# A change to a kernel

A Trainium2 kernel in raw Bass. Each change is traced through the code before it is run; then its result is given, and at the end why.

## The inputs

From the reference program:

~~~python
kernel_name = 'mk_vit_tower_d1_tok_img768_r4_30b605'
~~~

The reference program's inputs, by name, type and shape:

~~~text
x: float32 [64, 3, 128, 128]
L0_tok_Wq: float32 [64, 768, 192]
L0_tok_bq: float32 [64, 192]
L0_tok_Wk: float32 [64, 768, 192]
L0_tok_bk: float32 [64, 192]
L0_tok_Wv: float32 [64, 768, 192]
L0_tok_bv: float32 [64, 192]
L0_tok_ln_g: float32 [192]
L0_tok_ln_b: float32 [192]
L0_tok_p1_w: float32 [768, 192]
L0_tok_p1_b: float32 [192]
L0_tok_w0: float32 [192, 768]
L0_tok_b0: float32 [768]
L0_tok_w1: float32 [768, 768]
L0_tok_b1: float32 [768]
L0_tok_w2: float32 [768, 768]
L0_tok_b2: float32 [768]
L0_tok_w3: float32 [768, 768]
L0_tok_b3: float32 [768]
L0_tok_w4: float32 [768, 192]
L0_tok_b4: float32 [192]
L0_tok_p2_w: float32 [192, 192]
L0_tok_p2_b: float32 [192]
L0_attn_ln_in_g: float32 [192]
L0_attn_ln_in_b: float32 [192]
L0_attn_Wk: float32 [768, 192]
L0_attn_Wv: float32 [768, 192]
L0_attn_Wq: float32 [768, 192]
L0_attn_km_w1: float32 [48, 192]
L0_attn_km_b1: float32 [48]
L0_attn_km_w2: float32 [768, 48]
L0_attn_km_b2: float32 [768]
L0_attn_vm_w1: float32 [48, 192]
L0_attn_vm_b1: float32 [48]
L0_attn_vm_w2: float32 [768, 48]
L0_attn_vm_b2: float32 [768]
L0_attn_qm_w1: float32 [48, 192]
L0_attn_qm_b1: float32 [48]
L0_attn_qm_w2: float32 [768, 48]
L0_attn_qm_b2: float32 [768]
L0_attn_lnk_g: float32 [64]
L0_attn_lnk_b: float32 [64]
L0_attn_lnv_g: float32 [64]
L0_attn_lnv_b: float32 [64]
L0_attn_lnq_g: float32 [64]
L0_attn_lnq_b: float32 [64]
L0_attn_Wo: float32 [192, 768]
L0_attn_lr_scale: float32 [12]
L0_attn_Wg: float32 [192, 192]
L0_attn_bg: float32 [192]
L0_ffn_W1: float32 [128, 192]
L0_ffn_b1: float32 [128]
L0_ffn_W2: float32 [192, 128]
L0_ffn_b2: float32 [192]
L0_ffn_Wo: float32 [192, 192]
L0_ffn_bo: float32 [192]
L0_ffn_gamma: float32 [192]
L0_ffn_beta: float32 [192]
~~~

## The kernel

This version passes the check below. Parts that the changes do not touch are left out, as marked.

~~~python
import concourse.bass as bass
from concourse import mybir
from contextlib import ExitStack
F32 = mybir.dt.float32
F32R = mybir.dt.float32r
ALU = mybir.AluOpType
ACT = mybir.ActivationFunctionType
AX = mybir.AxisListType.X
P = 128
BATCH = 64
NPATCH = 64
INF = 768
CH = INF // P
ATT = 192
HALF = ATT // 2
HID = 768
HC = HID // P
PAIRS = NPATCH // 2
TILES = BATCH // 2
HEADS = 12
HD = 64
KD = HEADS * HD
ALL = 3 * KD
GROUPS = ALL // HD
MOD = ATT // 4
R2 = ATT - P
AUG = R2 + MOD + 1
INNER = 128
BLK = 16
NBLK = P // BLK
SEQ = 64
BPS = SEQ // BLK
HH = HEADS // 2
BLK_PITCH = BLK * SEQ + BLK
HEAD_PITCH = NBLK * BLK_PITCH
EPS = 1e-5
NORM_AT = 500
MOD_PAIR = R2 + MOD
PIECE_BANK = (0, 1, 0, 7, 7, 7)
PIECES = [(0, 512, 0), (512, 256, 0), (768, 256, 1), (1024, 512, 1), (1536, 512, 2), (2048, 256, 2)]
SIGNALS = """
 first_in0 first_in1 first_in2 chain_in1 chain_in2 last_in par_in cw_in bt_mm bt_copied bt_ready eff_mm eff_ready ffn_mm ffn_cols ffn_ready lr_exp
# ... lines 43 to 59 left out
        self.half = it + (u - off) // 2
# ... lines 61 to 75 left out
def build(nc, d, out):
    with ExitStack() as ctx:
        def sb(name, shape, dt=F32):
            return ctx.enter_context(nc.sbuf_tensor(name, shape, dt))
        S = {n: ctx.enter_context(nc.semaphore(n)) for n in SIGNALS}
        PS = ctx.enter_context(nc.psum_tensor("PS", [P, 8, 512], F32))
        n_dram = nc.dram_tensor("n_scratch", (HEADS * HEAD_PITCH,), F32, kind="Internal").ap()
        i_dram = nc.dram_tensor("i_scratch", (HEADS, NBLK, BLK, BLK), F32, kind="Internal").ap()
        h_dram = nc.dram_tensor("h_scratch", (BATCH, NPATCH, ATT), F32, kind="Internal").ap()
        cst = sb("cst", [P, 2 * P + 3 * SEQ + 2])
        ident = cst[:, 0:P]
# ... lines 87 to 91 left out
        lnin_g1, lnin_g2, lnin_b1, lnin_b2 = [vecs[:, i:i + 1] for i in range(4)]
        lnk_g, lnk_b, lnq_g, lnq_b = [vecs[:, i:i + 1] for i in range(4, 8)]
        ffn_b1 = vecs[:, 8:9]
# ... lines 95 to 99 left out
        ffn_bias = sb("ffn_bias", [P, ATT])
# ... lines 101 to 115 left out
        ffn1a = sb("ffn1a", [P, INNER])
        ffn1b = sb("ffn1b", [R2, INNER])
        ffn_w2 = sb("ffn_w2", [HALF, 2, INNER])
        ffn_wo = sb("ffn_wo", [HALF, 2, ATT])
        ffn2 = sb("ffn2", [INNER, ATT])
# ... lines 121 to 185 left out
        x_aug = part("second", P, 4, P)
        xg1 = part("second", P, P)
        xg2 = part("second", R2 + 1, P)
# ... lines 189 to 217 left out
        y2 = part("second", P, ATT)
        y2T1 = part("second", P, P)
        y2T2 = part("second", R2, P)
        f1 = part("second", P, P)
        f2 = part("second", P, ATT)
# ... lines 223 to 227 left out
        def settled(engine):
            engine.nop(nofuse=True)
        def need(engine, signal, count):
            if count > 0:
                engine.wait_ge(S[signal], count)
        def upto(n, per=1, part=None):
            return min(per * n + (per if part is None else part), per * TILES)
        def live(n):
            return 0 <= n < TILES
        @block.sync
        def _(sp):
# ... lines 239 to 315 left out
            def load_h(dst, signal, n):
                sp.dma_start(dst[n % 2][:, :], h_tiles[n]).then_inc(S[f"{signal}{n % 2}"], 16)
            def store_result(m):
                sp.wait_ge(S["res_ready"], m + 1)
                settled(sp)
                sp.dma_start(out_tiles[m], res[m % 2][:, :]).then_inc(S[f"out{m % 2}"], 16)
# ... lines 322 to 344 left out
                sp.dma_start(blocks[:, :, :], diagonal).then_inc(S["gather_done"], 16)
            load_h(hp, "hp_in", 0)
            load_h(hp, "hp_in", 1)
            for s in range(TILES + 5):
                x, j, k, m = s, s - 2, s - 3, s - 5
                if live(k):
                    scatter_inverse(k)
                    need(sp, "h2_ready", k - 1)
                    settled(sp)
                    load_h(hr, "hr_in", k)
                if live(x + 2):
                    need(sp, "x_ready", x + 1)
                    settled(sp)
                    load_h(hp, "hp_in", x + 2)
                if live(j):
                    gather_blocks(j)
                if live(m):
                    store_result(m)
            sp.wait_ge(S["out0"], TILES // 2 * 16)
            sp.wait_ge(S["out1"], TILES // 2 * 16)
            settled(sp)
        @block.tensor
        def _(pe):
            def mm(dst, lhsT, rhs, first=True, last=True):
                return nc.tensor.matmul(dst, lhsT, rhs, start=first, stop=last)
# ... lines 370 to 495 left out
                for i in range(HH):
                    last = mm(PS[:, (2, 3, 5)[i // 2], i % 2 * ATT:(i % 2 + 1) * ATT], spread[:, :], wo[:, i, :])
                last.then_inc(S["fold_mm"], 1)
            def turn_x(x, j):
                pe.wait_ge(S["xh_ready"], x + 1)
                need(pe, "norm_copied", upto(j, 2))
                need(pe, "mod_ready", 3 * x)
                for k, src in enumerate((xh, xn)):
                    nc.tensor.transpose(PS[:, 6, 2 * k * P:2 * k * P + P], src[:, 0:P], ident)
                    last = nc.tensor.transpose(PS[0:R2, 6, 2 * k * P + P:2 * k * P + 2 * P], src[:, P:ATT], ident)
                last.then_inc(S["xT_mm"], 1)
            def modifier(x):
                pe.wait_ge(S["xlin_copied"], 2 * x + 2)
                pe.wait_ge(S["xgate_copied"], 2 * x + 2)
                for part, (w, rows) in enumerate(((mod1a, P), (mod1b, R2))):
                    for i, (first, cols) in enumerate(((0, slice(0, MOD_PAIR)), (R2, slice(MOD_PAIR, MOD_PAIR + MOD)))):
                        last = nc.tensor.matmul(PS[first:MOD_PAIR, 6, i * P:(i + 1) * P], w[:, cols],
                                                x_aug[0:rows, part, :], start=part == 0 and i == 0, stop=part == 1,
                                                skip_group_check=True)
                last.then_inc(S["mod_mm"], 1)
            def gates(x):
                pe.wait_ge(S["xgate_copied"], 2 * x + 2)
                need(pe, "at_ready", upto(x - 2, 4))
                need(pe, "n_ready", upto(x - 2, 4))
                mm(PS[:, 4, 0:ATT], xg1[:, :], gate_a[:, :], True, False)
                mm(PS[:, 4, 0:ATT], xg2[:, :], gate_b[:, :], False, True).then_inc(S["gate_mm"], 1)
            def project(t, pieces):
                for i in pieces:
                    col, width, m = PIECES[i]
                    if i == 0:
                        pe.wait_ge(S["xr_ready"], t + 1)
                        need(pe, "c_ready", upto(t - 3, 2))
                    if i == 1:
                        need(pe, "outT_ready", upto(t - 3, 2))
                    if i == 2:
                        pe.wait_ge(S["raw_ready"], 6 * t + 1)
                    if i == 3:
                        need(pe, "gated_ready", upto(t - 3))
                    if i in (4, 5):
                        pe.wait_ge(S["raw_ready"], 6 * t + i)
                    dst = PS[:, PIECE_BANK[i], 0:width]
                    n = 0
                    for k, parts in ((0, P), (1, AUG)):
# ... lines 539 to 543 left out
            def turn_kq(j):
# ... lines 545 to 547 left out
                need(pe, "at_ready", 4 * j)
                need(pe, "n_ready", 4 * j)
                need(pe, "z_ready", upto(j - 2, 2))
                need(pe, "y2T_ready", upto(j - 3, 2))
                need(pe, "f1_ready", upto(j - 3))
                need(pe, "gate_ready", upto(j + 1))
                for m, i, bank, at in [(0, i, 2, i) for i in range(4)] + [(1, i, 4, i) for i in range(4)]\
                        + [(0, 4, 3, 0), (0, 5, 3, 1), (1, 4, 3, 2), (1, 5, 3, 3)]:
                    last = nc.tensor.transpose(PS[:, bank, at * P:(at + 1) * P], kq[:, m * KD + i * P:m * KD + (i + 1) * P], ident)
                    if at == 3:
                        last.then_inc(S["kqT_mm"], 1)
            def key_norms(j):
                pe.wait_ge(S["ksq_ready"], j + 1)
                need(pe, "mod_ready", upto(j + 1, 3))
                need(pe, "f2_ready", upto(j - 3))
                settled(pe)
                for i in range(HH):
                    for e in range(2):
                        tokens = slice(64 * e, 64 * e + 64)
                        for odd, bank in enumerate((6, 7)):
                            rows = slice(64 * odd, 64 * odd + 64)
                            last = mm(PS[tokens, bank, NORM_AT + i:NORM_AT + i + 1], ksq[rows, i, tokens], head_ones[rows, odd:odd + 1])
                last.then_inc(S["norm_mm"], 1)
            def grams(j, half):
                if half == 0:
                    pe.wait_ge(S["kqT_ready"], 4 * j + 4)
                    need(pe, "outT_ready", upto(j - 2, 2))
                settled(pe)
                for i in (range(4), range(4, 6))[half]:
                    for odd, e, first, count in ((0, 0, 0, 2), (1, 1, 0, 1), (0, 1, 0, 2), (1, 0, 0, 1), (1, 1, 1, 1), (1, 0, 1, 1)):
# ... lines 578 to 604 left out
            def cols_of(src):
                return lambda rows, h: src[rows, h * HD:(h + 1) * HD]
            def form_e(k):
                pe.wait_ge(S["scatter_done"], (k + 1) * NBLK * 16)
                pe.wait_ge(S["n_ready"], 4 * k + 4)
                need(pe, "raw_ready", upto(k + 2, 6, 3))
                need(pe, "outT_ready", upto(k - 1, 2))
                across(in_f, nmat[k % 2], lambda rows, h: dT[rows, h, :], True).then_inc(S["f_mm"], 1)
            def start_y(k):
                pe.wait_ge(S["rscale_ready"], k + 1)
                pe.wait_ge(S["et_ready"], 2 * k + 2)
                across(in_a, dT, cols_of(rhs[k % 2]), False).then_inc(S["y_mm"], 1)
            def first_order(k, i):
                pe.wait_ge(S["y_ready"], 2 * k + i + 1)
                along(i, in_a, cols_of(y), False, False).then_inc(S["a1_mm"], 1)
            def second_order(k, i):
                pe.wait_ge(S["c1_ready"], 2 * k + i + 1)
                if i == 0:
                    need(pe, "at_ready", upto(k + 1, 4))
                    need(pe, "n_ready", upto(k + 1, 4))
                along(i, in_z, cols_of(c1), True, True).then_inc(S["z_mm"], 1)
            def third_order(k, i):
                pe.wait_ge(S["z_ready"], 2 * k + i + 1)
                along(i, in_a, cols_of(z), False, True).then_inc(S["a2_mm"], 1)
            def read_out(k):
                pe.wait_ge(S["c_ready"], 2 * k + 2)
                settled(pe)
                for h in range(HEADS):
                    odd = h % 2
                    for e in range(2):
# ... lines 635 to 638 left out
                last.then_inc(S["out_mm"], 1)
            def weigh_out(l):
                pe.wait_ge(S["outT_ready"], 2 * l + 2)
                need(pe, "raw_ready", upto(l + 2, 6))
                need(pe, "f2_ready", l)
                need(pe, "norm_copied", upto(l + 2, 2))
                for i in range(HH):
                    last = mm(PS[:, 7, 0:ATT], outT[:, i, :], wo[:, i, :], i == 0, i == HH - 1)
                last.then_inc(S["wo_mm"], 1)
            def turn_y2(l):
                pe.wait_ge(S["y2_ready"], l + 1)
                need(pe, "at_ready", upto(l + 2, 4))
                need(pe, "n_ready", upto(l + 2, 4))
                nc.tensor.transpose(PS[:, 3, 0:P], y2[:, 0:P], ident)
                nc.tensor.transpose(PS[0:R2, 3, P:2 * P], y2[:, P:ATT], ident).then_inc(S["y2T_mm"], 1)
            def ffn_first(l):
                pe.wait_ge(S["y2T_ready"], 2 * l + 2)
                mm(PS[:, 3, 2 * P:3 * P], ffn1a[:, :], y2T1[:, :], True, False)
                mm(PS[:, 3, 2 * P:3 * P], ffn1b[:, :], y2T2[:, :], False, True).then_inc(S["f1_mm"], 1)
            def ffn_second(l):
                pe.wait_ge(S["f1_ready"], l + 1)
                need(pe, "raw_ready", upto(l + 3, 6))
                mm(PS[:, 7, 0:ATT], f1[:, :], ffn2[:, :]).then_inc(S["f2_mm"], 1)
            for s in range(TILES + 5):
                x, t, j, k, l, m = s, s - 1, s - 2, s - 3, s - 4, s - 5
                if live(j):
                    turn_kq(j)
                if live(m):
                    ffn_second(m)
                if live(l):
                    read_out(l)
                if live(t):
                    project(t, range(0, 1))
                if live(j):
                    key_norms(j)
                    grams(j, 0)
                    grams(j, 1)
                if live(l):
                    weigh_out(l)
                if live(t):
                    project(t, range(1, 3))
                if live(x):
                    turn_x(x, j)
                if live(t):
                    project(t, range(3, 4))
                if live(k):
                    form_e(k)
                if live(x):
                    modifier(x)
                if live(k):
                    start_y(k)
                if live(t):
                    project(t, range(4, 5))
                if live(k):
                    first_order(k, 0)
                    first_order(k, 1)
                if live(t):
                    project(t, range(5, 6))
                if live(k):
                    second_order(k, 0)
                    second_order(k, 1)
                if live(x):
                    gates(x)
                if live(l):
                    turn_y2(l)
                if live(k):
                    third_order(k, 0)
                    third_order(k, 1)
                if live(l):
                    ffn_first(l)
                if s == 1:
                    spread_shift()
        @block.scalar
        def _(act):
# ... lines 713 to 779 left out
                act.activation(ksq[:, :, :], kqT[:, :, 0, :], ACT.Square).then_inc(S["ksq_ready"], 1)
            def take_piece(t, i):
                col, width, m = PIECES[i]
                act.wait_ge(S["piece_mm"], 6 * t + i + 1)
                if i == 0:
                    need(act, "kq_ready", 2 * t)
                    need(act, "sq_ready", 3 * t)
                if i == 4:
                    need(act, "vs_ready", t)
                act.activation(raw[:, col:col + width], PS[:, PIECE_BANK[i], 0:width], ACT.Copy).then_inc(S["raw_ready"], 1)
            def squares(t, m):
                act.wait_ge(S["raw_ready"], 6 * t + 2 * m + 2)
                need(act, "ssq_ready", 3 * (t - 1) + m + 1)
                act.activation(sq[:, m * KD:(m + 1) * KD], raw[:, m * KD:(m + 1) * KD], ACT.Square, scale=HD ** -0.5).then_inc(S["sq_ready"], 1)
            def copy_x(x):
                act.wait_ge(S["xT_mm"], x + 1)
                need(act, "xr_ready", x)
                need(act, "gate_mm", x)
                act.activation(x_aug[:, 0, :], PS[:, 6, 0:P], ACT.Identity, scale=lnin_g1, bias=lnin_b1).then_inc(S["xlin_copied"], 1)
                act.activation(x_aug[0:R2, 1:4, :], PS[0:R2, 6, P:2 * P].unsqueeze(1).to_broadcast([R2, 3, P]), ACT.Identity,
                               scale=vecs[0:R2, 9:10], bias=vecs[0:R2, 10:11]).then_inc(S["xlin_copied"], 1)
                act.activation(xg1[:, :], PS[:, 6, 2 * P:3 * P], ACT.Copy).then_inc(S["xgate_copied"], 1)
                act.activation(xg2[0:R2, :], PS[0:R2, 6, 3 * P:4 * P], ACT.Copy).then_inc(S["xgate_copied"], 1)
            def gelu(x):
                act.wait_ge(S["mod_mm"], x + 1)
                rows = slice(R2, R2 + MOD)
                for m, (at, i) in enumerate(((slice(0, MOD), 0), (rows, 0), (rows, 1))):
                    act.activation(x_aug[rows, 1 + m, :], PS[at, 6, i * P:(i + 1) * P], ACT.Gelu,
                                   bias=mod_bias[at, i:i + 1]).then_inc(S["mod_ready"], 1)
            def odd_heads(buf, i):
                return buf.rearrange("p (g o d) -> p g o d", o=2, d=HD)[:, :, i, :]
            def in_bank(bank):
                return PS[:, bank, 0:HH * HD].rearrange("p (g d) -> p g d", d=HD)
            def take_y(k, i):
                act.wait_ge(S["y_mm"], k + 1)
                need(act, "a1_mm", 2 * k)
                act.activation(odd_heads(y, i), in_bank((0, 1)[i]), ACT.Copy).then_inc(S["y_ready"], 1)
            def take_c1(k, i):
                act.wait_ge(S["a1_mm"], 2 * k + i + 1)
                need(act, "z_mm", 2 * k)
                act.activation(odd_heads(c1, i), in_bank((0, 1)[i]), ACT.Copy).then_inc(S["c1_ready"], 1)
            def take_z(k, i):
                act.wait_ge(S["z_mm"], 2 * k + i + 1)
                need(act, "a2_mm", 2 * k)
                act.activation(odd_heads(z, i), in_bank((5, 2)[i]), ACT.Copy).then_inc(S["z_ready"], 1)
            def take_c(k, i):
                act.wait_ge(S["a2_mm"], 2 * k + i + 1)
                need(act, "out_mm", k)
                act.activation(odd_heads(c, i), in_bank((0, 1)[i]), ACT.Copy).then_inc(S["c_ready"], 1)
            def copy_y2(l):
                act.wait_ge(S["y2T_mm"], l + 1)
                need(act, "f1_mm", l)
                act.activation(y2T1[:, :], PS[:, 3, 0:P], ACT.Copy).then_inc(S["y2T_ready"], 1)
                act.activation(y2T2[:, :], PS[0:R2, 3, P:2 * P], ACT.Copy).then_inc(S["y2T_ready"], 1)
            def relu(l):
                act.wait_ge(S["f1_mm"], l + 1)
                need(act, "f2_mm", l)
                act.activation(f1[:, :], PS[:, 3, 2 * P:3 * P], ACT.Relu, bias=ffn_b1).then_inc(S["f1_ready"], 1)
            def high_part(x):
                act.wait_ge(S["mod_ready"], 3 * x + 3)
                act.wait_ge(S["xlin_copied"], 2 * x + 2)
                need(act, "piece_mm", 6 * (x - 1))
                need(act, "xr_ready", x - 1)
                act.activation(xr_hi[x % 2][:, :, :], x_aug[:, :, :], ACT.Copy).then_inc(S["xr_hi"], 1)
# ... lines 844 to 851 left out
            def open_gate(x):
                act.wait_ge(S["gate_mm"], x + 1)
                need(act, "gated_ready", x - 3)
                act.activation(gate[x % 4][:, :], PS[:, 4, 0:ATT], ACT.Tanh, scale=0.5).then_inc(S["gate_ready"], 1)
            def mean_square(l):
                act.wait_ge(S["f2_ready"], l + 1)
                need(act, "f_eps", l)
                act.activation(fsq[:, :], f2[:, :], ACT.Square, scale=float(ATT) ** -0.5, accum_out=tr[:, 2:3])\
                   .then_inc(S["fsq_ready"], 1)
            for s in range(TILES + 5):
                x, t, j, k, l, m = s, s - 1, s - 2, s - 3, s - 4, s - 5
                if live(j):
                    affine_kq(j)
                    key_squares(j)
                if live(l):
                    turned_out(l)
                if live(t):
                    take_piece(t, 0)
                if live(j):
                    scale_v(j)
                if live(t):
                    take_piece(t, 1)
                    squares(t, 0)
                    take_piece(t, 2)
                if live(m):
                    mean_square(m)
                if live(x):
                    copy_x(x)
                if live(t):
                    take_piece(t, 3)
                    squares(t, 1)
                if live(x):
                    gelu(x)
                    high_part(x)
                if live(k):
                    take_y(k, 0)
                    take_y(k, 1)
                if live(t):
                    take_piece(t, 4)
                if live(k):
                    take_c1(k, 0)
                    take_c1(k, 1)
                if live(t):
                    take_piece(t, 5)
                    squares(t, 2)
                if live(k):
                    take_z(k, 0)
                    take_z(k, 1)
                if live(x):
                    open_gate(x)
                if live(l):
                    copy_y2(l)
                if live(k):
                    take_c(k, 0)
                    take_c(k, 1)
                if live(l):
                    relu(l)
        @block.gpsimd
        def _(pool):
            for i, value in enumerate((-0.5, 0.5, -1.0, EPS, 1.0 / HD, 1e-6)):
# ... lines 912 to 960 left out
            def shifted_residual(l):
                pool.wait_ge(S["h2_ready"], l + 1)
                need(pool, "res_ready", l)
                pool.tensor_tensor(h2b[:, :], h2[:, :], beta[:, :], ALU.add).then_inc(S["h2b_ready"], 1)
# ... lines 965 to 982 left out
                pool.tensor_tensor(rs[:, cols], rs_var[:, cols], root[:, cols], ALU.pow).then_inc(S["rs_ready"], 1)
            for s in range(-1, TILES + 5):
                x, t, j, l, m = s, s - 1, s - 2, s - 4, s - 5
                if live(x + 1):
                    input_rstds(x + 1)
                if live(j):
                    key_lengths(j)
                    scaled_mask(j)
                if live(l):
                    residual_rstd(l)
                if live(t):
                    head_rstds(t, 0)
                if live(m):
                    output_rstd(m)
                if live(t):
                    head_rstds(t, 1)
                    head_rstds(t, 2)
                if live(l):
                    shifted_residual(l)
        @block.vector
        def _(dve):
            dve.wait_ge(S["par_in"], 20 * 16)
# ... lines 1005 to 1182 left out
            def moments(t, m):
                dve.wait_ge(S["sq_ready"], 3 * t + m + 1)
                need(dve, "rs_var", 3 * (t - 1) + m + 1)
                dve.tensor_reduce(ssq[:, m * HEADS:(m + 1) * HEADS], sq.rearrange("p (g d) -> p g d", d=HD)
                                  [:, m * HEADS:(m + 1) * HEADS, :], AX, ALU.add).then_inc(S["ssq_ready"], 1)
# ... lines 1188 to 1194 left out
            def take_e(k, i):
                dve.wait_ge(S["f_mm"], k + 1)
                need(dve, "a2_mm", 2 * k)
                dve.tensor_tensor(eT[:, i:HEADS:2, :], PS[:, i, 0:HH * SEQ].rearrange("p (h t) -> p h t", h=HH),
                                  mask_e.unsqueeze(1).to_broadcast([P, HH, SEQ]), ALU.mult).then_inc(S["et_ready"], 1)
            def gate_and_add(l):
                dve.wait_ge(S["wo_mm"], l + 1)
                dve.wait_ge(S["gate_ready"], l + 1)
                dve.scalar_tensor_tensor(out=gated[:, :], in0=gate[l % 4][:, :], scalar=1.0, in1=PS[:, 7, 0:ATT],
                                         op0=ALU.add, op1=ALU.mult).then_inc(S["gated_ready"], 1)
                dve.wait_ge(S["gated_ready"], l + 1)
                dve.wait_ge(S[f"hr_in{l % 2}"], (l // 2 + 1) * 16)
                need(dve, "h2b_ready", l)
                dve.tensor_tensor(h2[:, :], gated[:, :], hr[l % 2][:, :], ALU.add).then_inc(S["h2_ready"], 1)
# ... lines 1209 to 1214 left out
            def norm_h2(l):
                dve.wait_ge(S["t_rstd"], l + 1)
                dve.wait_ge(S["tvar_ready"], l + 1)
                need(dve, "y2T_mm", l)
                dve.tensor_scalar(y2[:, :], h2[:, :], tvar[:, 0:1], tr[:, 1:2], ALU.subtract, ALU.mult).then_inc(S["y2_ready"], 1)
# ... lines 1220 to 1229 left out
                                      mask_a.unsqueeze(1).to_broadcast([P, (4, 2)[half], SEQ]), ALU.mult).then_inc(S["at_ready"], 1)
            def take_n(j, half):
                dve.wait_ge(S["ns_ready"], j + 1)
                need(dve, "n_stored", 32 * (j - 1))
                need(dve, "f_mm", j - 1)
                for odd in range(2):
                    dve.tensor_tensor(nmat[j % 2][:, heads_of(odd, half), :], gram_half(odd, half, 0),
                                      nscale[:, heads_of(odd, half), :], ALU.mult).then_inc(S["n_ready"], 1)
            def take_norm(j):
                dve.wait_ge(S["norm_mm"], j + 1)
                need(dve, "n1", j)
                for odd, bank in enumerate((6, 7)):
                    dve.tensor_copy(norm[:, 0, odd:HEADS:2], PS[:, bank, NORM_AT:NORM_AT + HH]).then_inc(S["norm_copied"], 1)
            def inverse_norms(j):
                dve.wait_ge(S["n1"], j + 1)
# ... lines 1245 to 1281 left out
                dve.tensor_tensor(xr_lo[x % 2][:, :, :], x_aug[:, :, :], xr_hi[x % 2][:, :, :].bitcast(F32), ALU.subtract).then_inc(S["xr_ready"], 1)
            def ffn_out(l):
                dve.wait_ge(S["f2_mm"], l + 1)
                need(dve, "fsq_ready", l)
                need(dve, "fg_ready", l)
                dve.tensor_tensor(f2[:, :], PS[:, 7, 0:ATT], ffn_bias[:, :], ALU.add).then_inc(S["f2_ready"], 1)
            def result(m):
                dve.wait_ge(S["f2_ready"], m + 1)
                dve.wait_ge(S["f_rstd"], m + 1)
# ... lines 1291 to 1296 left out
                dve.tensor_tensor(res[m % 2][:, :], fg[:, :], h2b[:, :], ALU.add).then_inc(S["res_ready"], 1)
            for s in range(-1, TILES + 5):
                x, t, j, k, l, m = s, s - 1, s - 2, s - 3, s - 4, s - 5
                if live(m):
                    ffn_out(m)
                if live(x + 1):
                    moments_h(x + 1)
                if live(j):
                    take_norm(j)
                    take_a(j, 0)
                    take_a(j, 1)
                    inverse_norms(j)
                if live(l):
                    gate_and_add(l)
                if live(j):
                    take_n(j, 0)
                    take_n(j, 1)
                if live(k):
                    take_e(k, 0)
                    take_e(k, 1)
                if live(t):
                    moments(t, 0)
                    moments(t, 1)
                if live(l):
                    norm_h2(l)
                if live(x):
                    low_part(x)
                if live(j):
                    right_side(j)
                if live(x + 1):
                    normalise(x + 1)
                if live(m):
                    result(m)
                if live(t):
                    scale(t, 0)
                    scale(t, 1)
                    moments(t, 2)
                if live(j):
                    invert_small(j)
                    join(j, 4, 3).then_inc(S["sub_step"], 1)
                    join(j, 8, 5).then_inc(S["d_ready"], 1)
                if s == 1:
                    fold_weights()
def host_layout(i):
    import numpy as np
# ... lines 1342 to 1392 left out
def kernel(**inputs):
# ... lines 1394 to 1398 left out
    d = {k[3:]: nc.dram_tensor(k, v.shape, mybir.dt.from_np(v.dtype), kind="ExternalInput").ap() for k, v in arrays.items()}
    out = nc.dram_tensor("out", (BATCH, NPATCH, ATT), F32, kind="ExternalOutput").ap()
# ... lines 1401 to 1403 left out
~~~

## The check

Each version is built for the chip and then run in the instruction-level simulator with its race detector on. The run must end, and the outputs must be finite and agree with the reference within bounds. A version can fail by a data race, a semaphore race, a deadlock, NaN or inf, wrong values, a read of memory that it has not written, or a refusal by the build. The simulator fills memory that was never written with NaN and refuses most reads of bytes that still belong to an earlier tile.

## Change 1, to the kernel above

~~~diff
--- before.py
+++ after.py
@@ -36,7 +36,9 @@
 EPS = 1e-5
 NORM_AT = 500
 MOD_PAIR = R2 + MOD
-PIECE_BANK = (0, 1, 0, 7, 7, 7)
+PIECE_BANK = (4, 7, 6, 0, 0, 1)
+PIECE_NTH = (3, 1, 4, 2, 5, 6)
+RAW_NTH = (2, 1, 4, 3, 5, 6)
 PIECES = [(0, 512, 0), (512, 256, 0), (768, 256, 1), (1024, 512, 1), (1536, 512, 2), (2048, 256, 2)]
 SIGNALS = """
  first_in0 first_in1 first_in2 chain_in1 chain_in2 last_in par_in cw_in bt_mm bt_copied bt_ready eff_mm eff_ready ffn_mm ffn_cols ffn_ready lr_exp
@@ -345,10 +347,13 @@
                 sp.dma_start(blocks[:, :, :], diagonal).then_inc(S["gather_done"], 16)
             load_h(hp, "hp_in", 0)
             load_h(hp, "hp_in", 1)
-            for s in range(TILES + 5):
-                x, j, k, m = s, s - 2, s - 3, s - 5
+            for s in range(TILES + 6):
+                x, j, k, done = s, s - 2, s - 3, s - 6
                 if live(k):
                     scatter_inverse(k)
+                if live(j):
+                    gather_blocks(j)
+                if live(k):
                     need(sp, "h2_ready", k - 1)
                     settled(sp)
                     load_h(hr, "hr_in", k)
@@ -356,10 +361,8 @@
                     need(sp, "x_ready", x + 1)
                     settled(sp)
                     load_h(hp, "hp_in", x + 2)
-                if live(j):
-                    gather_blocks(j)
-                if live(m):
-                    store_result(m)
+                if live(done):
+                    store_result(done)
             sp.wait_ge(S["out0"], TILES // 2 * 16)
             sp.wait_ge(S["out1"], TILES // 2 * 16)
             settled(sp)
@@ -496,20 +499,20 @@
                 for i in range(HH):
                     last = mm(PS[:, (2, 3, 5)[i // 2], i % 2 * ATT:(i % 2 + 1) * ATT], spread[:, :], wo[:, i, :])
                 last.then_inc(S["fold_mm"], 1)
-            def turn_x(x, j):
+            def turn_x(x):
                 pe.wait_ge(S["xh_ready"], x + 1)
-                need(pe, "norm_copied", upto(j, 2))
-                need(pe, "mod_ready", 3 * x)
+                need(pe, "outT_ready", upto(x - 4, 2))
                 for k, src in enumerate((xh, xn)):
-                    nc.tensor.transpose(PS[:, 6, 2 * k * P:2 * k * P + P], src[:, 0:P], ident)
-                    last = nc.tensor.transpose(PS[0:R2, 6, 2 * k * P + P:2 * k * P + 2 * P], src[:, P:ATT], ident)
+                    nc.tensor.transpose(PS[:, 1, 2 * k * P:2 * k * P + P], src[:, 0:P], ident)
+                    last = nc.tensor.transpose(PS[0:R2, 1, 2 * k * P + P:2 * k * P + 2 * P], src[:, P:ATT], ident)
                 last.then_inc(S["xT_mm"], 1)
             def modifier(x):
                 pe.wait_ge(S["xlin_copied"], 2 * x + 2)
                 pe.wait_ge(S["xgate_copied"], 2 * x + 2)
+                need(pe, "gated_ready", upto(x - 4))
                 for part, (w, rows) in enumerate(((mod1a, P), (mod1b, R2))):
                     for i, (first, cols) in enumerate(((0, slice(0, MOD_PAIR)), (R2, slice(MOD_PAIR, MOD_PAIR + MOD)))):
-                        last = nc.tensor.matmul(PS[first:MOD_PAIR, 6, i * P:(i + 1) * P], w[:, cols],
+                        last = nc.tensor.matmul(PS[first:MOD_PAIR, 7, i * P:(i + 1) * P], w[:, cols],
                                                 x_aug[0:rows, part, :], start=part == 0 and i == 0, stop=part == 1,
                                                 skip_group_check=True)
                 last.then_inc(S["mod_mm"], 1)
@@ -522,17 +525,21 @@
             def project(t, pieces):
                 for i in pieces:
                     col, width, m = PIECES[i]
+                    if i == 1:
+                        pe.wait_ge(S["xr_ready"], t + 1)
+                        pe.wait_ge(S["mod_ready"], 3 * t + 3)
+                    if i == 3:
+                        need(pe, "c_ready", upto(t - 3, 2))
                     if i == 0:
-                        pe.wait_ge(S["xr_ready"], t + 1)
-                        need(pe, "c_ready", upto(t - 3, 2))
-                    if i == 1:
+                        need(pe, "kqT_ready", upto(t - 1, 4))
+                    if i == 2:
+                        need(pe, "norm_copied", upto(t - 1, 2))
+                    if i == 4:
+                        pe.wait_ge(S["raw_ready"], 6 * t + RAW_NTH[3])
+                    if i == 5:
                         need(pe, "outT_ready", upto(t - 3, 2))
-                    if i == 2:
-                        pe.wait_ge(S["raw_ready"], 6 * t + 1)
-                    if i == 3:
-                        need(pe, "gated_ready", upto(t - 3))
-                    if i in (4, 5):
-                        pe.wait_ge(S["raw_ready"], 6 * t + i)
+                        pe.wait_ge(S["xlin_copied"], upto(t + 1, 2))
+                        pe.wait_ge(S["xgate_copied"], upto(t + 1, 2))
                     dst = PS[:, PIECE_BANK[i], 0:width]
                     n = 0
                     for k, parts in ((0, P), (1, AUG)):
@@ -548,8 +555,6 @@
                 need(pe, "at_ready", 4 * j)
                 need(pe, "n_ready", 4 * j)
                 need(pe, "z_ready", upto(j - 2, 2))
-                need(pe, "y2T_ready", upto(j - 3, 2))
-                need(pe, "f1_ready", upto(j - 3))
                 need(pe, "gate_ready", upto(j + 1))
                 for m, i, bank, at in [(0, i, 2, i) for i in range(4)] + [(1, i, 4, i) for i in range(4)]\
                         + [(0, 4, 3, 0), (0, 5, 3, 1), (1, 4, 3, 2), (1, 5, 3, 3)]:
@@ -558,19 +563,20 @@
                         last.then_inc(S["kqT_mm"], 1)
             def key_norms(j):
                 pe.wait_ge(S["ksq_ready"], j + 1)
-                need(pe, "mod_ready", upto(j + 1, 3))
-                need(pe, "f2_ready", upto(j - 3))
+                need(pe, "f1_ready", upto(j - 3))
                 settled(pe)
                 for i in range(HH):
                     for e in range(2):
                         tokens = slice(64 * e, 64 * e + 64)
-                        for odd, bank in enumerate((6, 7)):
+                        for odd, bank in enumerate((6, 3)):
                             rows = slice(64 * odd, 64 * odd + 64)
                             last = mm(PS[tokens, bank, NORM_AT + i:NORM_AT + i + 1], ksq[rows, i, tokens], head_ones[rows, odd:odd + 1])
                 last.then_inc(S["norm_mm"], 1)
             def grams(j, half):
                 if half == 0:
                     pe.wait_ge(S["kqT_ready"], 4 * j + 4)
+                    pe.wait_ge(S["norm_copied"], 2 * j + 2)
+                    need(pe, "raw_ready", upto(j + 1, 6, RAW_NTH[0]))
                     need(pe, "outT_ready", upto(j - 2, 2))
                 settled(pe)
                 for i in (range(4), range(4, 6))[half]:
@@ -607,7 +613,7 @@
             def form_e(k):
                 pe.wait_ge(S["scatter_done"], (k + 1) * NBLK * 16)
                 pe.wait_ge(S["n_ready"], 4 * k + 4)
-                need(pe, "raw_ready", upto(k + 2, 6, 3))
+                need(pe, "raw_ready", upto(k + 2, 6))
                 need(pe, "outT_ready", upto(k - 1, 2))
                 across(in_f, nmat[k % 2], lambda rows, h: dT[rows, h, :], True).then_inc(S["f_mm"], 1)
             def start_y(k):
@@ -622,12 +628,14 @@
                 if i == 0:
                     need(pe, "at_ready", upto(k + 1, 4))
                     need(pe, "n_ready", upto(k + 1, 4))
+                    need(pe, "f2_ready", upto(k - 2))
                 along(i, in_z, cols_of(c1), True, True).then_inc(S["z_mm"], 1)
             def third_order(k, i):
                 pe.wait_ge(S["z_ready"], 2 * k + i + 1)
                 along(i, in_a, cols_of(z), False, True).then_inc(S["a2_mm"], 1)
             def read_out(k):
                 pe.wait_ge(S["c_ready"], 2 * k + 2)
+                need(pe, "f2_ready", upto(k - 2))
                 settled(pe)
                 for h in range(HEADS):
                     odd = h % 2
@@ -639,73 +647,71 @@
                 last.then_inc(S["out_mm"], 1)
             def weigh_out(l):
                 pe.wait_ge(S["outT_ready"], 2 * l + 2)
-                need(pe, "raw_ready", upto(l + 2, 6))
-                need(pe, "f2_ready", l)
-                need(pe, "norm_copied", upto(l + 2, 2))
+                need(pe, "raw_ready", upto(l + 3, 6, RAW_NTH[1]))
                 for i in range(HH):
                     last = mm(PS[:, 7, 0:ATT], outT[:, i, :], wo[:, i, :], i == 0, i == HH - 1)
                 last.then_inc(S["wo_mm"], 1)
             def turn_y2(l):
                 pe.wait_ge(S["y2_ready"], l + 1)
-                need(pe, "at_ready", upto(l + 2, 4))
-                need(pe, "n_ready", upto(l + 2, 4))
-                nc.tensor.transpose(PS[:, 3, 0:P], y2[:, 0:P], ident)
-                nc.tensor.transpose(PS[0:R2, 3, P:2 * P], y2[:, P:ATT], ident).then_inc(S["y2T_mm"], 1)
+                need(pe, "norm_copied", upto(l + 2, 2))
+                need(pe, "raw_ready", upto(l + 3, 6, RAW_NTH[2]))
+                nc.tensor.transpose(PS[:, 6, 0:P], y2[:, 0:P], ident)
+                nc.tensor.transpose(PS[0:R2, 6, P:2 * P], y2[:, P:ATT], ident).then_inc(S["y2T_mm"], 1)
             def ffn_first(l):
                 pe.wait_ge(S["y2T_ready"], 2 * l + 2)
-                mm(PS[:, 3, 2 * P:3 * P], ffn1a[:, :], y2T1[:, :], True, False)
-                mm(PS[:, 3, 2 * P:3 * P], ffn1b[:, :], y2T2[:, :], False, True).then_inc(S["f1_mm"], 1)
-            def ffn_second(l):
-                pe.wait_ge(S["f1_ready"], l + 1)
-                need(pe, "raw_ready", upto(l + 3, 6))
-                mm(PS[:, 7, 0:ATT], f1[:, :], ffn2[:, :]).then_inc(S["f2_mm"], 1)
+                mm(PS[:, 6, 2 * P:3 * P], ffn1a[:, :], y2T1[:, :], True, False)
+                mm(PS[:, 6, 2 * P:3 * P], ffn1b[:, :], y2T2[:, :], False, True).then_inc(S["f1_mm"], 1)
+            def ffn_second(m):
+                pe.wait_ge(S["f1_ready"], m + 1)
+                need(pe, "at_ready", upto(m + 3, 4))
+                need(pe, "n_ready", upto(m + 3, 4))
+                need(pe, "outT_ready", upto(m + 1, 2))
+                mm(PS[:, 5, 0:ATT], f1[:, :], ffn2[:, :]).then_inc(S["f2_mm"], 1)
             for s in range(TILES + 5):
                 x, t, j, k, l, m = s, s - 1, s - 2, s - 3, s - 4, s - 5
+                if live(l):
+                    third_order(l, 1)
                 if live(j):
                     turn_kq(j)
+                if live(t):
+                    project(t, (1,))
+                if live(l):
+                    read_out(l)
+                if live(t):
+                    project(t, (3, 0))
+                if live(j):
+                    key_norms(j)
+                if live(l):
+                    weigh_out(l)
+                if live(t):
+                    project(t, (2,))
+                if live(x):
+                    turn_x(x)
+                if live(j):
+                    grams(j, 0)
+                    grams(j, 1)
+                if live(t):
+                    project(t, (4, 5))
+                if live(x):
+                    modifier(x)
+                if live(l):
+                    turn_y2(l)
+                if live(k):
+                    form_e(k)
                 if live(m):
                     ffn_second(m)
                 if live(l):
-                    read_out(l)
-                if live(t):
-                    project(t, range(0, 1))
-                if live(j):
-                    key_norms(j)
-                    grams(j, 0)
-                    grams(j, 1)
-                if live(l):
-                    weigh_out(l)
-                if live(t):
-                    project(t, range(1, 3))
-                if live(x):
-                    turn_x(x, j)
-                if live(t):
-                    project(t, range(3, 4))
-                if live(k):
-                    form_e(k)
-                if live(x):
-                    modifier(x)
+                    ffn_first(l)
                 if live(k):
                     start_y(k)
-                if live(t):
-                    project(t, range(4, 5))
+                if live(x):
+                    gates(x)
                 if live(k):
                     first_order(k, 0)
                     first_order(k, 1)
-                if live(t):
-                    project(t, range(5, 6))
-                if live(k):
                     second_order(k, 0)
                     second_order(k, 1)
-                if live(x):
-                    gates(x)
-                if live(l):
-                    turn_y2(l)
-                if live(k):
                     third_order(k, 0)
-                    third_order(k, 1)
-                if live(l):
-                    ffn_first(l)
                 if s == 1:
                     spread_shift()
         @block.scalar
@@ -780,12 +786,16 @@
                 act.activation(ksq[:, :, :], kqT[:, :, 0, :], ACT.Square).then_inc(S["ksq_ready"], 1)
             def take_piece(t, i):
                 col, width, m = PIECES[i]
-                act.wait_ge(S["piece_mm"], 6 * t + i + 1)
-                if i == 0:
+                act.wait_ge(S["piece_mm"], 6 * t + PIECE_NTH[i])
+                if i == 1:
+                    need(act, "kq_ready", 2 * t - 1)
+                    need(act, "sq_ready", 3 * t - 2)
+                if i == 3:
                     need(act, "kq_ready", 2 * t)
-                    need(act, "sq_ready", 3 * t)
+                    need(act, "sq_ready", 3 * t - 1)
                 if i == 4:
                     need(act, "vs_ready", t)
+                    need(act, "sq_ready", 3 * t)
                 act.activation(raw[:, col:col + width], PS[:, PIECE_BANK[i], 0:width], ACT.Copy).then_inc(S["raw_ready"], 1)
             def squares(t, m):
                 act.wait_ge(S["raw_ready"], 6 * t + 2 * m + 2)
@@ -795,16 +805,16 @@
                 act.wait_ge(S["xT_mm"], x + 1)
                 need(act, "xr_ready", x)
                 need(act, "gate_mm", x)
-                act.activation(x_aug[:, 0, :], PS[:, 6, 0:P], ACT.Identity, scale=lnin_g1, bias=lnin_b1).then_inc(S["xlin_copied"], 1)
-                act.activation(x_aug[0:R2, 1:4, :], PS[0:R2, 6, P:2 * P].unsqueeze(1).to_broadcast([R2, 3, P]), ACT.Identity,
+                act.activation(x_aug[:, 0, :], PS[:, 1, 0:P], ACT.Identity, scale=lnin_g1, bias=lnin_b1).then_inc(S["xlin_copied"], 1)
+                act.activation(x_aug[0:R2, 1:4, :], PS[0:R2, 1, P:2 * P].unsqueeze(1).to_broadcast([R2, 3, P]), ACT.Identity,
                                scale=vecs[0:R2, 9:10], bias=vecs[0:R2, 10:11]).then_inc(S["xlin_copied"], 1)
-                act.activation(xg1[:, :], PS[:, 6, 2 * P:3 * P], ACT.Copy).then_inc(S["xgate_copied"], 1)
-                act.activation(xg2[0:R2, :], PS[0:R2, 6, 3 * P:4 * P], ACT.Copy).then_inc(S["xgate_copied"], 1)
+                act.activation(xg1[:, :], PS[:, 1, 2 * P:3 * P], ACT.Copy).then_inc(S["xgate_copied"], 1)
+                act.activation(xg2[0:R2, :], PS[0:R2, 1, 3 * P:4 * P], ACT.Copy).then_inc(S["xgate_copied"], 1)
             def gelu(x):
                 act.wait_ge(S["mod_mm"], x + 1)
                 rows = slice(R2, R2 + MOD)
                 for m, (at, i) in enumerate(((slice(0, MOD), 0), (rows, 0), (rows, 1))):
-                    act.activation(x_aug[rows, 1 + m, :], PS[at, 6, i * P:(i + 1) * P], ACT.Gelu,
+                    act.activation(x_aug[rows, 1 + m, :], PS[at, 7, i * P:(i + 1) * P], ACT.Gelu,
                                    bias=mod_bias[at, i:i + 1]).then_inc(S["mod_ready"], 1)
             def odd_heads(buf, i):
                 return buf.rearrange("p (g o d) -> p g o d", o=2, d=HD)[:, :, i, :]
@@ -829,12 +839,12 @@
             def copy_y2(l):
                 act.wait_ge(S["y2T_mm"], l + 1)
                 need(act, "f1_mm", l)
-                act.activation(y2T1[:, :], PS[:, 3, 0:P], ACT.Copy).then_inc(S["y2T_ready"], 1)
-                act.activation(y2T2[:, :], PS[0:R2, 3, P:2 * P], ACT.Copy).then_inc(S["y2T_ready"], 1)
+                act.activation(y2T1[:, :], PS[:, 6, 0:P], ACT.Copy).then_inc(S["y2T_ready"], 1)
+                act.activation(y2T2[:, :], PS[0:R2, 6, P:2 * P], ACT.Copy).then_inc(S["y2T_ready"], 1)
             def relu(l):
                 act.wait_ge(S["f1_mm"], l + 1)
                 need(act, "f2_mm", l)
-                act.activation(f1[:, :], PS[:, 3, 2 * P:3 * P], ACT.Relu, bias=ffn_b1).then_inc(S["f1_ready"], 1)
+                act.activation(f1[:, :], PS[:, 6, 2 * P:3 * P], ACT.Relu, bias=ffn_b1).then_inc(S["f1_ready"], 1)
             def high_part(x):
                 act.wait_ge(S["mod_ready"], 3 * x + 3)
                 act.wait_ge(S["xlin_copied"], 2 * x + 2)
@@ -862,50 +872,49 @@
                 x, t, j, k, l, m = s, s - 1, s - 2, s - 3, s - 4, s - 5
                 if live(j):
                     affine_kq(j)
+                if live(t):
+                    take_piece(t, 1)
+                if live(j):
                     key_squares(j)
                 if live(l):
                     turned_out(l)
                 if live(t):
                     take_piece(t, 0)
+                    squares(t, 0)
+                    take_piece(t, 3)
                 if live(j):
                     scale_v(j)
-                if live(t):
-                    take_piece(t, 1)
-                    squares(t, 0)
-                    take_piece(t, 2)
-                if live(m):
-                    mean_square(m)
                 if live(x):
                     copy_x(x)
                 if live(t):
-                    take_piece(t, 3)
+                    take_piece(t, 2)
+                    take_piece(t, 4)
+                    take_piece(t, 5)
                     squares(t, 1)
+                if live(l):
+                    copy_y2(l)
+                if live(t):
+                    squares(t, 2)
                 if live(x):
                     gelu(x)
                     high_part(x)
                 if live(k):
                     take_y(k, 0)
                     take_y(k, 1)
-                if live(t):
-                    take_piece(t, 4)
+                if live(m):
+                    mean_square(m)
+                if live(x):
+                    open_gate(x)
                 if live(k):
                     take_c1(k, 0)
                     take_c1(k, 1)
-                if live(t):
-                    take_piece(t, 5)
-                    squares(t, 2)
-                if live(k):
                     take_z(k, 0)
                     take_z(k, 1)
-                if live(x):
-                    open_gate(x)
                 if live(l):
-                    copy_y2(l)
+                    relu(l)
                 if live(k):
                     take_c(k, 0)
                     take_c(k, 1)
-                if live(l):
-                    relu(l)
         @block.gpsimd
         def _(pool):
             for i, value in enumerate((-0.5, 0.5, -1.0, EPS, 1.0 / HD, 1e-6)):
@@ -983,22 +992,22 @@
                 pool.tensor_tensor(rs[:, cols], rs_var[:, cols], root[:, cols], ALU.pow).then_inc(S["rs_ready"], 1)
             for s in range(-1, TILES + 5):
                 x, t, j, l, m = s, s - 1, s - 2, s - 4, s - 5
-                if live(x + 1):
-                    input_rstds(x + 1)
                 if live(j):
                     key_lengths(j)
+                if live(m):
+                    shifted_residual(m)
+                if live(j):
                     scaled_mask(j)
                 if live(l):
                     residual_rstd(l)
                 if live(t):
                     head_rstds(t, 0)
+                    head_rstds(t, 1)
+                    head_rstds(t, 2)
+                if live(x + 1):
+                    input_rstds(x + 1)
                 if live(m):
                     output_rstd(m)
-                if live(t):
-                    head_rstds(t, 1)
-                    head_rstds(t, 2)
-                if live(l):
-                    shifted_residual(l)
         @block.vector
         def _(dve):
             dve.wait_ge(S["par_in"], 20 * 16)
@@ -1197,11 +1206,12 @@
                 need(dve, "a2_mm", 2 * k)
                 dve.tensor_tensor(eT[:, i:HEADS:2, :], PS[:, i, 0:HH * SEQ].rearrange("p (h t) -> p h t", h=HH),
                                   mask_e.unsqueeze(1).to_broadcast([P, HH, SEQ]), ALU.mult).then_inc(S["et_ready"], 1)
-            def gate_and_add(l):
+            def gate_out(l):
                 dve.wait_ge(S["wo_mm"], l + 1)
                 dve.wait_ge(S["gate_ready"], l + 1)
                 dve.scalar_tensor_tensor(out=gated[:, :], in0=gate[l % 4][:, :], scalar=1.0, in1=PS[:, 7, 0:ATT],
                                          op0=ALU.add, op1=ALU.mult).then_inc(S["gated_ready"], 1)
+            def add_residual(l):
                 dve.wait_ge(S["gated_ready"], l + 1)
                 dve.wait_ge(S[f"hr_in{l % 2}"], (l // 2 + 1) * 16)
                 need(dve, "h2b_ready", l)
@@ -1230,6 +1240,7 @@
                                       mask_a.unsqueeze(1).to_broadcast([P, (4, 2)[half], SEQ]), ALU.mult).then_inc(S["at_ready"], 1)
             def take_n(j, half):
                 dve.wait_ge(S["ns_ready"], j + 1)
+                dve.wait_ge(S["ga_mm"], 2 * j + half + 1)
                 need(dve, "n_stored", 32 * (j - 1))
                 need(dve, "f_mm", j - 1)
                 for odd in range(2):
@@ -1238,7 +1249,7 @@
             def take_norm(j):
                 dve.wait_ge(S["norm_mm"], j + 1)
                 need(dve, "n1", j)
-                for odd, bank in enumerate((6, 7)):
+                for odd, bank in enumerate((6, 3)):
                     dve.tensor_copy(norm[:, 0, odd:HEADS:2], PS[:, bank, NORM_AT:NORM_AT + HH]).then_inc(S["norm_copied"], 1)
             def inverse_norms(j):
                 dve.wait_ge(S["n1"], j + 1)
@@ -1284,7 +1295,7 @@
                 dve.wait_ge(S["f2_mm"], l + 1)
                 need(dve, "fsq_ready", l)
                 need(dve, "fg_ready", l)
-                dve.tensor_tensor(f2[:, :], PS[:, 7, 0:ATT], ffn_bias[:, :], ALU.add).then_inc(S["f2_ready"], 1)
+                dve.tensor_tensor(f2[:, :], PS[:, 5, 0:ATT], ffn_bias[:, :], ALU.add).then_inc(S["f2_ready"], 1)
             def result(m):
                 dve.wait_ge(S["f2_ready"], m + 1)
                 dve.wait_ge(S["f_rstd"], m + 1)
@@ -1297,44 +1308,49 @@
                 dve.tensor_tensor(res[m % 2][:, :], fg[:, :], h2b[:, :], ALU.add).then_inc(S["res_ready"], 1)
             for s in range(-1, TILES + 5):
                 x, t, j, k, l, m = s, s - 1, s - 2, s - 3, s - 4, s - 5
-                if live(m):
-                    ffn_out(m)
-                if live(x + 1):
-                    moments_h(x + 1)
                 if live(j):
                     take_norm(j)
-                    take_a(j, 0)
-                    take_a(j, 1)
+                if live(x):
+                    normalise(x)
+                if live(t):
+                    moments(t, 0)
+                if live(l):
+                    gate_out(l)
+                if live(j):
                     inverse_norms(j)
                 if live(l):
-                    gate_and_add(l)
+                    add_residual(l)
                 if live(j):
                     take_n(j, 0)
                     take_n(j, 1)
+                if live(l):
+                    norm_h2(l)
+                if live(j):
+                    take_a(j, 0)
+                    take_a(j, 1)
+                    right_side(j)
                 if live(k):
                     take_e(k, 0)
                     take_e(k, 1)
                 if live(t):
-                    moments(t, 0)
                     moments(t, 1)
-                if live(l):
-                    norm_h2(l)
+                if live(m):
+                    ffn_out(m)
+                if live(t):
+                    moments(t, 2)
+                if live(x + 1):
+                    moments_h(x + 1)
                 if live(x):
                     low_part(x)
-                if live(j):
-                    right_side(j)
-                if live(x + 1):
-                    normalise(x + 1)
-                if live(m):
-                    result(m)
                 if live(t):
                     scale(t, 0)
                     scale(t, 1)
-                    moments(t, 2)
                 if live(j):
                     invert_small(j)
                     join(j, 4, 3).then_inc(S["sub_step"], 1)
                     join(j, 8, 5).then_inc(S["d_ready"], 1)
+                if live(m):
+                    result(m)
                 if s == 1:
                     fold_weights()
 def host_layout(i):
~~~

### Trace

**Step 1. Hunks in order.**
- `PIECE_BANK` becomes (4,7,6,0,0,1). `PIECE_NTH` and `RAW_NTH` are new.
- SP: `gather_blocks` moves ahead of the `hr`/`hp` loads. `store_result` runs one trip later, over TILES+6 trips.
- PE: `turn_x` moves from bank 6 to 1, and `modifier` from 6 to 7. `project` gets new waits.
- PE: `key_norms` uses banks 6 and 3, `turn_y2`/`ffn_first` use 6, `ffn_second` uses 5. `grams`, `form_e`, `second_order`, `read_out` and `weigh_out` get altered waits.
- PE loop reordered: `third_order(l, 1)` slips to the next trip.
- ACT: `take_piece` counts, bank operands and loop order.
- Pool: order changes, and `shifted_residual` moves to m.
- DVE: `gate_and_add` is split, `take_n` gains a `ga_mm` wait, banks follow, loop reordered, `normalise` runs one trip later.

**Step 2. Piece counts.** PE issues pieces 1,3,0,2,4,5, so the ordinals for pieces 0..5 are 3,1,4,2,5,6, equal to `PIECE_NTH`. ACT takes 1,0,3,2,4,5, giving 2,1,4,3,5,6, equal to `RAW_NTH`. `squares(t,0)` waits 6t+2 (pieces 1,0), `squares(t,1)` 6t+4 (adding 3,2), `squares(t,2)` 6t+6. All columns are present.

**Step 3. Overwriting `raw`.** Piece 1 (512:768) waits `kq_ready` 2t-1 and `sq_ready` 3t-2, the key half of t-1. Piece 3 waits 2t and 3t-1, the query half, and piece 2 follows it on ACT. Piece 4 waits `vs_ready` t and `sq_ready` 3t. For t=0 `need` drops non-positive counts. Closed.

**Step 4. Bank 7.** Piece 1 at trip s waits `mod_ready` 3t+3, so the gelu reads are over. `weigh_out(l)` waits `raw_ready` 6t+1 (l+3=t). `modifier(x)` waits `gated_ready` x-3=l+1. At s=1 no l exists; `modifier(1)` waits `xlin_copied` 4, which ACT reaches only after `take_piece(0,1)` in its strict FIFO. Closed.

**Step 5. Bank 6.** `key_norms(j)` waits `f1_ready` j-2, covering relu(m). Its earlier piece 2 of tile j was read before `kq_ready`. Piece 2 of t waits `norm_copied` 2t. `turn_y2(l)` waits `raw_ready` 6t+4. Does anything protect relu(29) at s=34, where no `key_norms` runs and `ffn_second(29)` comes after `turn_y2(30)`? `read_out(30)` has waited `c_ready` 62, and ACT issues relu(29) before `take_c(30, 0)`. FIFO order covers it.

**Step 6. Bank 3.** Columns 500:506 overlap the query transpose at 384:512. `key_norms(j)` waits `ksq_ready` j+1, and `key_squares(j)` follows `affine_kq(j)` on ACT. While t is live, piece 0 also waits `kqT_ready` 4t=4j+4. At s=33 t=32 is dead, so ACT's FIFO stands between the affine reads and the norm writes; the Trainium skill's ScalarE queue is strict FIFO (PSUM page), so the order holds, though the inner lines of `affine_kq` are left out. `grams` waits `norm_copied` 2j+2 before writing the bank.

**Step 7. Bank 4.** Piece 0 waits `kqT_ready` 4t. `grams(j)` waits `raw_ready` 6t+2. `gates(x)` waits `at_ready`/`n_ready` 4(x-1)=4j+4. `turn_kq(j)` waits `gate_ready` j+2, the gate of the previous trip. A full ring.

**Step 8. Banks 0 and 1.** `third_order(l,1)` writes bank 1 after `c1` was taken. `read_out(l)` waits `c_ready` 2l+2. `turn_x` waits `outT_ready` 2(x-3)=2l+2. Piece 5 waits the four copies of x (2t+4=2x+2 each). Piece 3 waits `c_ready` 2l+2, piece 4 `raw_ready` 6t+3. `form_e(k)` waits `raw_ready` 6(k+3)=6t+6. For s=1 to 3, before `outT` exists, `turn_x` follows `turn_kq` or the `xr_ready` wait, which cover piece 5 and `copy_x`.

**Step 9. Bank 5.** `ffn_second(m)` waits both gram takes of j=m+3 and `outT_ready` 2l+2. `second_order(k)` waits `f2_ready` k-1=m+1. `read_out(l)` waits `f2_ready` l-1=m, the previous trip. At s=36 only m=31 remains and the waits clamp to 128 and 64. `grams` comes after `read_out`. Closed.

**Step 10. The split third order.** Could an operand be overwritten before `third_order(l,1)`? `take_e(k)` waits `a2_mm` 2k, `take_z` likewise, and the next `y` and `c1` come from PE work issued after it. The bodies of `along` and `across` are partly left out. No overwriter appears in the printed lines.

**Step 11. Deadlock, middle trip s=10** (x=10,t=9,j=8,k=7,l=6,m=5). PE `third_order(6,1)` needs z from s=9. ACT's `take_c(6,1)` at its trip 9 waits for exactly this instruction, which needs nothing later from ACT. Pieces 1,3,0 need earlier results plus `kqT_ready`. DVE's first item needs `key_norms(8)`, which PE reaches. `turn_x(10)` needs `normalise(10)`, next on DVE, whose rstd Pool issued at s=9. `weigh_out` feeds `gate_out`.
`grams(8)` feeds `take_n`; before it, Pool does `key_lengths`, `shifted_residual(5)` (h2 of the previous trip) and `scaled_mask`. `add_residual(6)` needs `h2b_ready` 6, which that Pool call gives. `turn_y2(6)` precedes `form_e(7)` on PE, and DVE does `norm_h2(6)` before `take_e(7)`. `ffn_second(5)` needs `take_a(8)`, before `take_e` on DVE. `start_y(7)` needs `take_e`; before it `ffn_first(6)` needs `copy_y2(6)`, which ACT reaches without `y_mm`. No cycle.

**Step 12. ACT, DVE and Pool tail.** `moments(t,2)` needs `squares(t,2)`, issued after `copy_y2`. `low_part` needs `high_part`, before `take_y`. `mean_square(m)` needs `ffn_out(m)`, after `take_e`. Pool `output_rstd` then `result(m)` close the trip. `relu(l)` waits `f2_mm` l=m+1, already issued.

**Step 13. `h2b` and `res`.** Pool now writes `h2b` for m in the trip that `result(m)` reads it; `result` waits `f_rstd` m+1, given after `shifted_residual(m)` in Pool order, with the same partitions per core. Any direct wait is in left-out lines. The next write waits `res_ready` m+1. `store_result(done)` at s=m+6 with `res_ready` still precedes the reuse by m+2. The last is done=31 at s=37.

**Step 14. SP order.** `gather_blocks(8)` waits on DVE work of this trip, which uses `hr` of l=6 (loaded at s=9) and `hp` loaded at s=8 or 9. Loads delayed behind the gather are used from the next trip on. Its body is left out.

**Step 15. First trips.** DVE at s=-1 does `moments_h(0)`, at s=0 `normalise(0)` before `moments_h(1)`. PE's left-out preamble may use banks 1 or 7; the printed lines show no conflict. `take_n` before `take_a` is covered by the new `ga_mm` wait.

**Step 16. Weighing.** Every bank move has a matching reader change and a wait. The riskiest access is `key_norms` in bank 3 over the query transposes, closed by `pe.wait_ge(S["ksq_ready"], j + 1)` with ACT's FIFO. The forecast is a pass; the left-out bodies and preamble are the remaining risk, mostly as a data race.

Verdict before the run: it passes the check (chance of passing: 80 in 100).

### Result

The version failed with a data race.

~~~text
PsumBankConflict: PSUM bank conflict (core 0): PE WRITE(PS) and the earlier Activation READ(PS) both use PSUM bank 4, partitions 0-31, and nothing orders them: the earlier instruction is Activation instruction #266 and engine PE is only synchronized with Activation instructions through #265.
Prior Instruction I-12740 : ACT Activation wait:S[gate_mm]>=1 out=[dt.float32@region_set+1936:[[31600, 128], [1, 192]]] in=[dt.float32@PS_set+2048:[[4096, 128], [1, 192]], 0, 0.5, 0] func=ActivationFunctionType.Tanh  update:S[gate_ready]++1
Current Instruction I-1753 :  PE Matmult out=[dt.float32@PS_set+2048:[[4096, 128], [1, 512]]] in=[dt.float32r@cw_hi_set:[[4608, 128], [1, 512]], dt.float32r@xr_hi0_set:[[512, 128], [1, 128]]] start_tensor_calc=True stop_tensor_calc=False tile_size=(128, 128) tile_position=(0, 0) 
~~~

## Trying a fix

The PE write is the first matmul of `project(0, (3, 0))` for piece 0, which `PIECE_BANK` now puts in bank 4. The earlier Activation read, #266, is the Tanh of `open_gate(0)`, waiting on `gate_mm` 1. In trip 0 PE issues `gates(0)`; in trip 1 piece 0 waits only `kqT_ready` `upto(-1, 4)`, which is 0 and dropped. The `xr_ready` and `mod_ready` waits cover Activation work ahead of `open_gate(0)`. Step 7's ring relies on `gate_ready` in `turn_kq(j)`, but j is -1 there, so that call is skipped. The repair must make piece 0 of tile t wait for t+1 gates. The piece's own branch supplies this at the first trip too. The printed first and last trips of the other banks keep a covering wait.

~~~diff
--- before.py
+++ after.py
@@ -533,4 +533,5 @@
                     if i == 0:
                         need(pe, "kqT_ready", upto(t - 1, 4))
+                        need(pe, "gate_ready", upto(t))
                     if i == 2:
                         need(pe, "norm_copied", upto(t - 1, 2))
~~~

At s=1 the new wait asks for `gate_ready` 1, which `open_gate(0)` gives in Activation's trip 0 after PE has issued `gates(0)`, so it cannot deadlock. From s=2 it equals the count that `turn_kq(j)` already waited for, j+2 = t+1, and adds no dependency. The only new cost is one wait. The remaining risk is a second race hidden by the first, most likely in left-out bodies whose order the change altered. Chance of passing: 80 in 100.

The patched version passed the check.

The run confirms that the `gate_ready` wait in piece 0 closes the reported race and that the checker found no second fault; the patched version was not run on a chip. The patch cures the fault and keeps the whole change: the wait adds order at s=1, and from s=2 repeats `turn_kq`'s. The cause's sentence that the other banks "keep a covering wait" leans on partly left-out bodies of `grams`, `read_out`, `across` and `along`. No other place needs mending in the printed lines.

## Why change 1 failed

The rule: a wait that is skipped, or whose count is dropped, gives no order in that trip. The new writer of a bank must be ordered after the last reader in every trip, the first included, by its own wait or by another order that holds there.

In the passing kernel piece 0 used bank 0. There the bank 4 writer after the gate of s=0 was `gates(1)`, whose `xgate_copied` 4 wait comes from `copy_x(1)`, behind `open_gate(0)` on ACT. From s=2 on, while `live(j)` holds, it was `turn_kq`, with its own wait.

By the Trainium skill's PSUM page, a PE write beside an ACT read of one bank and quadrant raises `PSUM_COLLISION`, and colliding reads return wrong data. The missing order is therefore real on a chip. Pieces 1 and 3 come between and may hide it by timing; not run.

The trace in hindsight. Step 7 went wrong. It set "`turn_kq(j)` waits `gate_ready` j+2" beside "Piece 0 waits `kqT_ready` 4t" and concluded "A full ring", from middle-trip indices only. It did not ask which of these waits exist at s=1, although `if live(j):` and the body of `need` are printed.

Step 15, "First trips", did not revisit bank 4, though step 8 did treat s=1 to 3 for bank 1. Step 16 repeated the error with "Every bank move has a matching reader change and a wait", and named `key_norms` in bank 3 as the riskiest access. The other counts recomputed from the printed lines agree with the code: `PIECE_NTH`, `RAW_NTH`, and the indices of steps 5, 8 and 9. The trace named no second fault, and the patched version showed none in the check.

To carry over. When a software-pipelined kernel moves an operation to a PSUM bank whose guard wait sits in another stage's function, check the first and last trips, where `live()` can skip that stage, and the first trips also for counts of zero or less, which `need` drops. In each, find what orders the write after the last reader of the bank.
